# A change to a kernel

A Trainium2 kernel in raw Bass. Each change is traced through the code before it is run; then its result is given, and at the end why.

## The inputs

From the reference program:

~~~python
kernel_name = 'mk_vit_tower_cls_d1_tok_img768_r4_33856c'
~~~

The reference program's inputs, by name, type and shape:

~~~text
x: float32 [64, 224, 224, 3]
cls_tok: float32 [1, 1, 192]
L0_tok_W: float32 [3840, 192]
L0_tok_b: float32 [192]
L0_attn_ww1: float32 [2304, 192]
L0_attn_ww2: float32 [192, 768]
L0_attn_bb2: float32 [192]
L0_attn_sx1: float32 []
L0_attn_zx1: float32 []
L0_attn_sw1: float32 []
L0_attn_zw1: float32 []
L0_attn_sq: float32 []
L0_attn_zq: float32 []
L0_attn_sk: float32 []
L0_attn_zk: float32 []
L0_attn_sa: float32 []
L0_attn_za: float32 []
L0_attn_sv: float32 []
L0_attn_zv: float32 []
L0_attn_sx2: float32 []
L0_attn_zx2: float32 []
L0_attn_sw2: float32 []
L0_attn_zw2: float32 []
L0_ffn_w_in: float32 [1024, 192]
L0_ffn_g_in: float32 [192]
L0_ffn_w_out: float32 [192, 512]
L0_ffn_g_out: float32 [512]
~~~

## The kernel

This version passes the check below. Parts that the changes do not touch are left out, as marked.

~~~python
import concourse.bass as bass
from concourse import mybir
from contextlib import ExitStack
def vit_tower_kernel(nc, xt, w_tok, tok_b, cls_tok, w1t, w2t, bb2, quant, w_in_t, g_in, w_out_t, g_out,
                     h_res, x_int, z_row, out):
    fp32, bf16, i16, i32 = mybir.dt.float32, mybir.dt.bfloat16, mybir.dt.int16, mybir.dt.int32
    ALU = mybir.AluOpType
    ACT = mybir.ActivationFunctionType
    AX = mybir.AxisListType
    B, N, D = out.shape
    HEADS, DH = 12, 64
    INNER = HEADS * DH
    KH = D // 2
    TOK = [(0, 128), (128, N - 128)]
    R1 = N - 128
# ... lines 16 to 18 left out
    HID = g_out.shape[0]
    PACK = 6
    LN_EPS, RMS_EPS, Q_EPS = 1e-5, 1e-6, 1e-5
    SX1, ZX1, SW1, ZW1, SQ, ZQ, SK, ZK, SA, ZA, SV, ZV, SX2, ZX2, SW2, ZW2 = range(16)
    ctx = ExitStack()
    with ctx:
        def sb(name, shape, dt):
            return ctx.enter_context(nc.sbuf_tensor(name, shape, dt))
        def sem(name):
            return ctx.enter_context(nc.semaphore(name))
        def wait(eng, s, value):
            if isinstance(value, int) and value <= 0:
                return
            eng.wait_ge(s, value)
        def wait_apart(eng, s, value):
            wait(eng, s, value)
            if not isinstance(value, int):
                eng.sem_inc(s_apart[eng.engine], 1)
        psum = ctx.enter_context(nc.psum_tensor("psum", [128, 8, 512], fp32))
        ident = sb("ident", [128, 128], bf16)
# ... lines 39 to 41 left out
        inv = sb("inv", [128, 16], fp32)
        zi = sb("zi", [128, 16], i32)
        zr = sb("zr", [128, 16], fp32)
        lo = sb("lo", [128, 16], fp32)
        hi = sb("hi", [128, 16], fp32)
        prod = sb("prod", [128, 8], fp32)
        fac = sb("fac", [128, 8], fp32)
        F_Q, F_K, F_V, F_EXP, F_O, F_Y = range(6)
        tokb = sb("tokb", [128, D], fp32)
        bb2b = sb("bb2b", [128, D], fp32)
        ginb = sb("ginb", [128, D], fp32)
        goutb = sb("goutb", [128, HID], fp32)
# ... lines 54 to 63 stand in the diff
        wmix = big[:, NR + NF:NR + NF + ND].rearrange("p (a b c) -> p a b c", a=2, b=2)
        xring = big[:, o_x:o_h].rearrange("p (a b) -> p a b", a=PACK)
        hb, hp = [big[:, o_h + k * NH:o_h + (k + 1) * NH].rearrange("p (a b c) -> p a b c", a=2, b=PACK)
# ... lines 67 to 70 left out
        rstd = sb("rstd", [128, PACK], fp32)
        rs = sb("rs", [128, 2, PACK], fp32)
        xi = big[:, o_xi:o_xb].bitcast(i16).rearrange("p (a b) -> p a b", a=PACK)
# ... lines 74 to 90 stand in the diff
        ex = big[:, 0:6 * HN].rearrange("p (i t h n) -> p i t h n", i=3, t=2, h=HEADS)
        zb = big[:, 6 * HN:8 * HN].rearrange("p (i h n) -> p i h n", i=2, h=HEADS)
        o_pt, n_pt = 8 * HN, 2 * HEADS * (N + 1)
        pT = big[:, o_pt:o_pt + n_pt].bitcast(bf16).rearrange("p (i t h n) -> p i t h n", i=2, t=2, h=HEADS)
# ... lines 95 to 97 left out
        sa_hot = sb("sa_hot", [128, 3, 32], fp32)
        pi = sb("pi", [128, 2, HEADS, N + 1], i16)
        oi = sb("oi", [128, 2, 6, N], i16)
        ob = sb("ob", [128, 6, N + 1], bf16)
        att = sb("att", [128, 2, 2, D], fp32)
        s_quant = sem("quant_loaded")
        s_apart = {e: sem(f"waited_{n}") for n, e in enumerate(
# ... lines 105 to 108 left out
        s_stepp = sem("pool_constant_step")
# ... lines 110 to 115 left out
        s_x = [sem(f"x_loaded_{s}") for s in range(PACK)]
# ... lines 117 to 121 left out
        s_rstd = sem("rstd_ready")
        s_rs = sem("rstd_over_s_ready")
        s_xi = sem("x_int16_ready")
# ... lines 125 to 133 stand in the diff
        s_exp = sem("exp_done")
        s_zsum = sem("softmax_summed")
        s_pad = sem("softmax_sum_padded")
        s_zt = sem("softmax_sum_turned")
# ... lines 138 to 142 left out
        s_pb = sem("probs_quantised")
        s_ob = sem("heads_quantised")
        s_added = [sem(f"attention_added_{p}") for p in range(2)]
# ... lines 146 to 174 left out
        def folds():
            for c in range(KC):
                halves = [(2 * c + half) // 3 for half in range(2)]
                parts = [(0, 128)] if c not in MIXED else [(0, 64), (64, 128)]
                for (p0, p1), quadrant in zip(parts, halves):
# ... lines 180 to 190 left out
                    yield both, wraw[p0:p1, c, 0, :], by_none
                    yield w[2], both, by_col
                    yield col, both, by_row
# ... lines 194 to 224 stand in the diff
            return [(-1, 1), (0, 0)], [(B - 1, (B - 1) % 2), (B, B % 2)]
# ... lines 226 to 238 stand in the diff
        st3 = sb("st3", [128, 2, 2, 6], fp32)
        mv3 = sb("mv3", [128, 2, 2, 2], fp32)
        zc = sb("zc", [128, 2, 2, D], fp32)
# ... lines 242 to 244 left out
        xflat = xring[:, :, :].rearrange("p a b -> p (a b)")
        yg = xflat[:, 0:4 * HID].rearrange("p (a b c) -> p a b c", a=2, b=2)
        silu, yy = [xflat[:, 2 * k * HID:2 * (k + 1) * HID].rearrange("p (a b) -> p a b", a=2) for k in (2, 3)]
# ... lines 248 to 254 stand in the diff
        def val(which, par, k, rows, n=None):
            return pt[0:rows, which, par, k, 0:n]
        def pair_of(t):
            def pair(lag):
# ... lines 259 to 271 left out
                step(t, t % 2)
        def pair_rows(dram, j, rows, n):
            return dram[bass.ds(j * 256, rows * n), :].rearrange("(a p) d -> p a d", p=rows)
# ... lines 275 to 281 stand in the diff
            img = dram[half * HB:(half + 1) * HB, :, :]
            if along_x:
                return img[:, bass.ds(t0, 4), :]
            return img[:, t0:t0 + 3 * GRID + 1:GRID, :]
        @block.sync
        def _(sp):
            sp.dma_start(wraw[:, :, :, :], w_tok).then_inc(s_wraw, 16)
            sp.dma_start(sc[:, :], quant.partition_broadcast(128)).then_inc(s_quant, 16)
# ... lines 290 to 295 stand in the diff
                    sp.dma_start(xring[:, s, :], xt[bass.ds(PACK * i + s, 1), :, :]
                                 .rearrange("a p n -> p (a n)")).then_inc(s_x[s], 16)
            load_pack(0)
            with sp.Fori(1, P_IN) as i:
                load_pack(i)
            for i in range(P_IN, LAST):
                load_pack(i)
# ... lines 303 to 316 stand in the diff
                    for g in range(3):
                        sp.dma_start(z_row[g, :, :], zinv[g:128:32, 0:N]).then_inc(s_zrow, 16)
                    wait_apart(sp, s_zrow, 48 * b)
                    wait_apart(sp, s_pi, 2 * b - 4)
                    for g in range(3):
# ... lines 322 to 328 stand in the diff
            def pair_step(t, par):
                if at := pair_of(t)(0):
                    r, n = at
                    wait_apart(sp, s_t["zc"], t - 1)
                    sp.dma_start(tin[0:r, par, 0:n, :], pair_rows(h_att, t, r, n)).then_inc(s_t3[par], 16)
            over_pairs(sp, pair_step)
            for p in range(2):
                sp.wait_ge(s_t3o[p], loads_of(NPAIR - 1 - (NPAIR - 1 - p) % 2, p))
# ... lines 337 to 343 stand in the diff
                act.wait_ge(s_xb, i + 1)
                act.wait_ge(s_hp, i + 1)
                for s in range(PACK):
                    g, half = s // 2, s % 2
# ... lines 348 to 351 left out
            def load_weight(n):
                w = (w1t, w2t, w_in_t, w_out_t)[n]
                wait(act, s_stage_free, n)
# ... lines 355 to 361 left out
            for i in range(PEEL, LAST):
                if (i - PEEL) in (0, 1, 3):
                    load_weight((0, 1, 3).index(i - PEEL) + 1)
                border = [(0, 1, True), (GRID - 1, 1, True), (1, 0, False), (1, GRID - 1, False)]
                store_pack(i, i % 2, *((i + 1, 1, True) if i < P_IN else border[i - P_IN]))
# ... lines 367 to 373 stand in the diff
                act.dma_start(dram[:, 0, :], src[0:B, 0, 2, :]).then_inc(s_st1[0], 16)
            def added(image, par):
# ... lines 376 to 415 stand in the diff
            factor = {}
            for k, name in ((F_Q, "q"), (F_K, "k"), (F_V, "v"), (F_EXP, "exp"), (F_O, "o"), (F_Y, "y")):
                factor[k] = act.alloc_register("factor_" + name)
                act.reg_load(factor[k], fac[0:1, k:k + 1].bitcast(i32))
            def image_step(b, par, tri):
                n = 0
                for u in range(U1):
                    U = U1 * b + u
                    if exists(b, 0):
                        g, t, r = u // 2, u % 2, TOK[u % 2][1]
                        act.wait_ge(s_scores, U + 1)
                        wait(act, s_pi, 2 * b - 5 + t)
                        act.activation(ex[0:r, tri, t, 4 * g:4 * g + 4, :].rearrange("p (a h) n -> p a h n", a=2),
                                       psum[0:r, 2 * t:2 * t + 2, 0:2 * N]
                                       .rearrange("p a (h n) -> p a h n", h=2), ACT.Exp,
                                       scale=factor[F_EXP]).then_inc(s_exp, 1)
# ... lines 432 to 435 left out
            def pair_step(t, par):
                pair, oth = pair_of(t), 1 - par
# ... lines 438 to 449 left out
                if at := pair(3):
                    r, n = at
                    for a in range(n):
                        act.wait_ge(s_t["hid"], 2 * (t - 3) + a + 1)
                        wait(act, s_t["y"], 2 * (t - 4) + a + 1)
                        act.activation(silu[0:r, a, :], psum[0:r, 2 * a + 1, :], ACT.Silu,
                                       scale=pt[0:r, 0, oth, F_, a:a + 1]).then_inc(s_t["silu"], 1)
                if at := pair(4):
# ... lines 458 to 460 left out
                    for a in range(n):
                        ins = act.activation(yi3[0:r, a, :], yg[0:r, par, a, :], ACT.Copy,
                                             scale=pt[0:r, 1, par, S_, a:a + 1])
# ... lines 464 to 502 left out
        def _(pool):
# ... lines 504 to 507 left out
            pool.wait_ge(s_stepp, 4)
            nc.gpsimd.affine_select(out=ident[:, :], in_=ident[:, :], compare_op=ALU.not_equal, fill=1.0,
                                    base=0, pattern=[[-1, 128]], channel_multiplier=1).then_inc(s_stepp, 1)
            pool.wait_ge(s_wraw, 16)
            for count, (dst, one, two) in enumerate(folds()):
                if two is None:
                    pool.wait_ge(s_weff0, 4)
                    nc.gpsimd.tensor_copy(dst, one).then_inc(s_weffe, 1)
                else:
                    nc.gpsimd.tensor_tensor(dst, one, two, ALU.add).then_inc(s_weffe, 1)
# ... lines 518 to 520 left out
            def pack_factors(i, par, k, s0, s1, r):
# ... lines 522 to 530 left out
                if not isinstance(i, int) or i > 1:
                    wait_apart(pool, s_st1[par], 16 * PACK * (i - par))
# ... lines 533 to 537 left out
            with pool.Fori(0, LAST // 2 - 1) as i:
                for par in range(2):
                    pack_factors(2 * i + 2 + par, par, 2 * i + 2 + par, 0, PACK, 128)
# ... lines 541 to 552 stand in the diff
                if at := pair(4):
                    r, n = at
                    wait_apart(pool, s_t["square"], t - 3)
                    wait_apart(pool, s_t["y_factors"], t - 5)
                    g.tensor_scalar(val(1, par, MS, r, n), val(1, par, T_, r, n), 1.0 / HID, RMS_EPS,
                                    ALU.mult, ALU.add).then_inc(s_t["yms"], 1)
# ... lines 559 to 561 left out
                if at := pair(0):
# ... lines 563 to 565 left out
                    g.tensor_scalar(val(0, par, MS, r, n), mv3[0:r, par, 0:n, 1], 1.0 + RMS_EPS,
                                    LN_EPS * RMS_EPS, ALU.mult, ALU.add).then_inc(s_t["vareps"], 1)
# ... lines 568 to 570 left out
                if at := pair(3):
                    r, n = at
                    for a in range(n):
                        pool.wait_ge(s_t["y"], 2 * (t - 3) + a + 1)
                        if a == 0:
                            wait(pool, s_t["yi"], t - 4)
# ... lines 577 to 580 left out
        def _(dve):
            v = nc.vector
            dve.wait_ge(s_wraw, 16)
            for k in range(1, 5):
                v.tensor_tensor(weff[:, 0, :, :], wraw[:, :, 0, :] if k == 1 else weff[:, 0, :, :],
                                wraw[:, :, k, :], ALU.add).then_inc(s_weff0, 1)
# ... lines 587 to 589 left out
            def const(ins):
                ins.then_inc(s_step, 1)
                n[0] += 1
                dve.wait_ge(s_step, n[0])
# ... lines 594 to 607 left out
            const(v.tensor_tensor(col(fac, F_O), col(prod, 2), col(inv, SX2), ALU.mult))
            const(v.tensor_tensor(col(fac, F_Y), col(sc, SX2), col(sc, SW2), ALU.mult))
            dve.wait_ge(s_bias, 80)
# ... lines 611 to 617 stand in the diff
            const(v.memset(sa_hot[:, :, :], 0.0))
            for g in range(3):
                const(v.tensor_copy(sa_hot[:, g, g:g + 1], col(sc, SA)))
            def clip(dst, src, s, r, which):
                return v.tensor_scalar(dst, src, lo[0:r, which:which + 1], hi[0:r, which:which + 1],
                                       ALU.max, ALU.min)
            def slot_stats(k, s, par, r, tile=None):
                if tile is None:
                    v.tensor_copy(hb[0:r, par, s, :], clsb[0:r, :]).then_inc(s_h, 1)
                else:
                    dve.wait_ge(s_emb, tile + 1)
                    v.tensor_tensor(hb[0:r, par, s, :], psum[0:r, s, 0:D], tokb[0:r, :], ALU.add).then_inc(s_h, 1)
                dve.wait_ge(s_h, k + 1)
                v.bn_stats(st[0:r, s, :], hb[0:r, par, s, :]).then_inc(s_st, 1)
            def quantise(i, par, k, s0, s1, r):
                dve.wait_ge(s_rs, k + 1)
                for s in range(s0, s1):
                    ins = v.tensor_scalar(xi[0:r, s, :], hb[0:r, par, s, :], mv[0:r, par, s, 0:1],
                                          rs[0:r, par, s:s + 1], ALU.subtract, ALU.mult)
                ins.then_inc(s_xi, 1)
# ... lines 638 to 644 stand in the diff
                for s in range(PACK):
                    slot_stats(PACK * i + s, s, par, 128, PACK * i + s)
                wait_apart(dve, s_st, PACK * (i + 1))
# ... lines 648 to 657 left out
            def quantise_weight(n, rows, cols, dst, scale, low, high):
                v.tensor_scalar(stage_i[0:rows, 0:cols], stage[0:rows, 0:cols], scale, None, ALU.mult)\
                    .then_inc(s_stage_free, 1)
                dve.wait_ge(s_stage_free, n + 1)
                v.tensor_scalar(dst, stage_i[0:rows, 0:cols], low, high, ALU.max, ALU.min).then_inc(s_wq, 1)
# ... lines 663 to 665 left out
            def ternary_weight(n, k, rows, cols, dst):
# ... lines 667 to 672 left out
                quantise_weight(n, rows, cols, dst, wsc[0:rows, k:k + 1], -1.0, 1.0)
            for n_w, i in enumerate(range(PEEL, LAST)):
                pack_step(i, i % 2)
# ... lines 676 to 683 stand in the diff
                elif n_w == 2:
                    ternary_sum(0, KH, 4 * HID)
                elif n_w == 3:
# ... lines 687 to 695 left out
            v.bn_aggr(mv[0:B, 0, 2, :], st[0:B, 2, :]).then_inc(s_mv, 1)
# ... lines 697 to 703 left out
            v.memset(psum[:, 4, N:NZ], 1.0).then_inc(s_pad, 1)
            quantise(LAST, 0, LAST, 2, 3, B)
            quantise(LAST, 0, LAST + 1, 0, 2, 128)
            def image_step(b, par, tri):
                nxt = 1 - par
                def clip_probs(image, ip, t):
                    r = TOK[t][1]
                    dve.wait_ge(s_pi, 2 * image + t + 1)
                    wait(dve, full["o"], 3 * (image - 1))
                    clip(pT[0:r, ip, t, :, 0:N], pi[0:r, t, :, 0:N], None, r, ZA).then_inc(s_pb, 1)
                def normalise(image, ip, it, t):
                    r = TOK[t][1]
                    dve.wait_ge(s_zb, 48 * (image + 1))
                    dve.wait_ge(s_exp, U1 * (image + 1))
                    wait(dve, s_pb, 2 * image + t - 1)
# ... lines 719 to 735 stand in the diff
                    dve.wait_ge(s_zt, b)
                    wait(dve, s_zinv, b - 1)
                    v.reciprocal(zti[:, :, 0:3], zt[:, :, 0:3]).then_inc(s_zti, 1)
# ... lines 739 to 757 stand in the diff
                x = "xy"[which]
                step, done = s_t[x + "_step"], s_t[x + "_factors"]
                V = lambda k: val(which, par, k, r, n)
                if phase == 0:
                    dve.wait_ge(s_t[x + "_rms"], j + 1)
                    wait(dve, s_t["y_amax" if which else "amax"], j + 1)
# ... lines 764 to 775 left out
            def pair_step(t, par):
                pair, oth = pair_of(t), 1 - par
# ... lines 778 to 783 left out
                def centre(a):
                    if (at := pair(0)) and a < at[1]:
                        r, n = at
                        if a == 0:
                            dve.wait_ge(s_t["mean_var"], t + 1)
                            wait(dve, s_t["xi"], t - 1)
                        ins = v.scalar_tensor_tensor(zc[0:r, par, a, :], tin[0:r, par, a, :],
# ... lines 791 to 839 left out
                if at := pair(5):
# ... lines 841 to 845 left out
                    for a in range(n):
                        ins = v.scalar_tensor_tensor(oo[0:r, oth, a, :], psum[0:r, 6, a * D:(a + 1) * D],
# ... lines 848 to 864 left out
        def _(pe):
            mm = nc.tensor.matmul
            def tile(s, cls, p0, r):
                for c in range(KC):
                    last = mm(psum[p0:p0 + r, s, 0:D], xring[:, s, c * 128 + p0:c * 128 + p0 + r],
                              weight_of(cls, c), start=(c == 0), stop=(c == KC - 1))
                return last
            def pack(i, cls):
                for s in range(PACK):
                    pe.wait_ge(s_x[s], 16 * (i + 1))
                    wait(pe, s_h, PACK * (i - 1) + s + 1)
# ... lines 876 to 880 left out
            for n, cls in enumerate([TOP, BOTTOM, LEFT, RIGHT]):
                pe.wait_ge(s_weffe, FOLDS)
                pack(P_IN + n, cls)
                if n % 2 == 1:
                    k = n // 2
                    rows = KH if k == 0 else 128
# ... lines 887 to 889 left out
            for s, pair in enumerate(CORNERS):
                pe.wait_ge(s_x[s], 16 * N_PACKS)
                pe.wait_ge(s_h, PACK * (LAST - 1) + s + 1)
                for side, cls in enumerate(pair):
                    last = tile(s, cls, side * B, B)
                last.then_inc(s_emb, 1)
# ... lines 896 to 987 stand in the diff
                    r, n = at
                    pe.wait_ge(s_t["xT_read"], t - 2)
                    for a in range(n):
                        wait(pe, s_t["y"], 2 * (t - 4) + a + 1)
                        for half in (1, 0):
                            for c in range(2):
                                last = mm(psum[0:r, 2 * a + half, :], zT3[:, oth, a, c, 0:r],
                                          winb[:, c, half * HID:(half + 1) * HID],
                                          start=(c == 0), stop=(c == 1))
                        last.then_inc(s_t["hid"], 1)
                if at := pair(2):
                    r, n = at
                    pe.wait_ge(s_t["xb"], t - 1)
                    wait(pe, s_t["xT_read"], t - 2)
                    dst = psum[0:KH, 4, :].bitcast(bf16)[:, 0:512].rearrange("p (a c n) -> p a c n", a=2, c=2)
                    for a in range(n):
                        for c in range(2):
                            last = nc.tensor.transpose(dst[:, a, c, 0:r], zb3[0:r, a, c * KH:(c + 1) * KH],
                                                       ident[0:r, 0:r])
                    last.then_inc(s_t["xT_summed"], 1)
                if at := pair(5):
                    r, n = at
                    pe.wait_ge(s_t["yb"], t - 4)
                    wait(pe, s_t["yT_read"], t - 5)
                    dst = psum[:, 5, :].bitcast(bf16).rearrange("p (a c n) -> p a c n", a=2, c=4)
                    for a in range(n):
                        for c in range(4):
                            last = nc.tensor.transpose(dst[:, a, c, 0:r], yb3[0:r, a, c * 128:(c + 1) * 128],
                                                       ident[0:r, 0:r])
                    last.then_inc(s_t["yT_summed"], 1)
                if at := pair(5):
                    r, n = at
                    pe.wait_ge(s_t["yT_read"], t - 4)
                    wait(pe, s_t["o_ready"], t - 5)
                    for a in range(n):
                        for c in range(4):
                            last = mm(psum[0:r, 6, a * D:(a + 1) * D], yT3[:, a, c, 0:r], woutb[:, c, :],
                                      start=(c == 0), stop=(c == 3))
                    last.then_inc(s_t["o_summed"], 1)
            over_pairs(pe, pair_step)
def kernel(**inputs):
# ... lines 1029 to 1032 left out
    B, IMG, _, C = x.shape
    P, G = 16, 14
    D = inputs["L0_tok_W"].shape[1]
# ... lines 1036 to 1043 left out
    xt = np.concatenate(tiles).reshape(98, 128, 6, 128).transpose(0, 3, 2, 1).reshape(98, 128, 768)
    w = np.asarray(inputs["L0_tok_W"]).reshape(2, P // 2, 2, P // 2, 5, C, D).transpose(0, 2, 1, 3, 5, 4, 6)
    w = w.reshape(6, 128, 5, D).transpose(1, 0, 2, 3)
# ... lines 1047 to 1056 stand in the diff
        "w_out_t": halves(np.asarray(inputs["L0_ffn_w_out"]), 128), "g_out": inputs["L0_ffn_g_out"],
    }
    arrays = {k: np.ascontiguousarray(a) for k, a in arrays.items()}
    nc = bacc.Bacc("TRN2", target_bir_lowering=False, num_devices=1)
    aps = [nc.dram_tensor(k, a.shape, mybir.dt.from_np(a.dtype), kind="ExternalInput").ap()
# ... lines 1062 to 1068 stand in the diff
    r = run_bass_kernel_spmd(nc, [arrays], core_ids=[0])
    return r.results[0]["out"]
~~~

## The check

Each version is built for the chip and then run in the instruction-level simulator with its race detector on. The run must end, and the outputs must be finite and agree with the reference within bounds. A version can fail by a data race, a semaphore race, a deadlock, NaN or inf, wrong values, a read of memory that it has not written, or a refusal by the build. The simulator fills memory that was never written with NaN and refuses most reads of bytes that still belong to an earlier tile. The race detector takes semaphore waits and drains, with what follows from them, as order. Queue order serves between TensorE's matmuls and transposes, except in the row-tile case below; on another engine it does not order a compute instruction's write after an earlier compute instruction's read, whatever the distance. It also counts as data races, when nothing orders them, two engines on one PSUM bank and 32-partition quadrant, reads included; two matmuls from different row tiles of one tiling mode into one bank and quadrant; and two Pool instructions in which different Q7 cores both read or both write the same 16 partitions, the cores being counted from each operand's start partition. A wait on an engine's compute instruction covers its earlier compute instructions. Most reads of SBUF or PSUM bytes last written under another tensor's name are refused, padding included.

## Change 1, to the kernel above

~~~diff
--- before.py
+++ after.py
@@ -54,10 +54,10 @@
         clsb = sb("clsb", [B, D], fp32)
         NR, NF, ND = KC * 5 * D, 4 * KC * D, 4 * D
         NX, NH = PACK * KC * 128, 2 * PACK * D
-        NI = PACK * D // 2
+        NI, XW = PACK * D // 2, 256
         o_x, o_h = NR + NF + ND, NR + NF + ND + NX
         o_xi, o_xb = o_h + 2 * NH, o_h + 2 * NH + NI
-        o_st = o_xb + NH // 2
+        o_st = o_xb + PACK * XW
         big = sb("big", [128, o_st + 3 * INNER], fp32)
         wraw = big[:, 0:NR].rearrange("p (a b c) -> p a b c", a=KC, b=5)
         weff = big[:, NR:NR + NF].rearrange("p (a b c) -> p a b c", a=4, b=KC)
@@ -74,17 +74,17 @@
         xb = big[:, o_xb:o_st].bitcast(bf16).rearrange("p (a b c) -> p a b c", a=2, b=PACK)
         stage = big[:, 0:NR]
         stage_i = big[:, o_st:o_st + 3 * INNER].bitcast(i16)
-        w1b = sb("w1b", [KH, 2, 3 * INNER], bf16)
+        w1b = sb("w1b", [128, 2, 3 * INNER], bf16)
         w2b = sb("w2b", [128, KC, D], bf16)
         winb = sb("winb", [KH, 2, 2 * HID], bf16)
         woutb = sb("woutb", [128, 4, D], bf16)
         wsum = sb("wsum", [128, 2], fp32)
         wdeq = sb("wdeq", [128, 2], fp32)
         wsc = sb("wsc", [128, 2], fp32)
-        xq = sb("xq", [128, 2, 2, D], bf16)
-        xT = sb("xT", [KH, 2, N], bf16)
-        qki = sb("qki", [128, 12, N], i16)
-        qkb = sb("qkb", [128, 2, 12, N + 1], bf16)
+        NT16 = (N + 15) // 16 * 16
+        xT = sb("xT", [128, 2, 2, 2, NT16], bf16)
+        qki = sb("qki", [128, 6, 2, N], i16)
+        qkb = sb("qkb", [128, 2, 12, 2, N + 1], bf16)
         vi = sb("vi", [128, 2, 2, INNER], i16)
         vb = sb("vb", [128, 3, 2, INNER], bf16)
         HN, NZ = HEADS * N, 224
@@ -125,9 +125,10 @@
         s_xb = sem("x_quantised")
         s_hp = sem("h_plus_bias_ready")
         s_st1 = [sem(f"stage1_stored_{p}") for p in range(2)]
-        s_xq = [sem(f"xq_loaded_{p}") for p in range(2)]
-        full = {k: sem(f"{k}_summed") for k in ("xt", "qk", "v", "o", "y")}
-        evac = {k: sem(f"{k}_read") for k in ("xt", "qk", "v", "o", "y")}
+        s_xpad = sem("x_rows_padded")
+        s_xT = [sem(f"xT_loaded_{p}") for p in range(4)]
+        full = {k: sem(f"{k}_summed") for k in ("qk", "v", "o", "y")}
+        evac = {k: sem(f"{k}_read") for k in ("qk", "v", "o", "y")}
         s_qkb = sem("qk_quantised")
         s_vb = sem("v_quantised")
         s_scores = sem("scores_summed")
@@ -194,31 +195,27 @@
                     for dst, src in same:
                         yield dst, src, None
         FOLDS = len(list(folds()))
-        SLOTS = [[("v", 3, 0), ("xt", 0, 1)],
-                 [("o", 0, -3), ("qk", 0, 1), ("qk", 1, 1)],
-                 [("o", 1, -3), ("qk", 2, 1), ("qk", 3, 1)],
-                 [("o", 2, -3), ("qk", 4, 1), ("qk", 5, 1)],
-                 [("v", 0, 1), ("v", 1, 1)],
-                 [("v", 2, 1), ("y", 0, -3), ("y", 1, -3)]]
+        SLOTS = [[("qk", 0, 2), ("qk", 1, 2)],
+                 [("qk", 2, 2), ("qk", 3, 2), ("o", 0, -3)],
+                 [("qk", 4, 2), ("qk", 5, 2)],
+                 [("v", 0, 1), ("v", 1, 1), ("o", 1, -3)],
+                 [("v", 2, 1), ("v", 3, 1)],
+                 [("y", 0, -4), ("o", 2, -3)]]
+        def pair_base(b):
+            return b - b % 2 + 2
         PIECES = [p for slot in SLOTS for p in slot]
-        PER = {"xt": 1, "qk": 6, "v": 4, "o": 3, "y": 2}
+        FIRST = [sum(len(slot) for slot in SLOTS[:u]) for u in range(6)]
+        PER = {"qk": 6, "v": 4, "o": 3, "y": 1}
         NP = len(PIECES)
         def exists(b, d):
-            return not isinstance(b, int) or 0 <= b + d < B
-        def nth(kind, k, image):
-            return PER[kind] * image + k + 1
-        def bank_of(n):
-            return 5 + (n % 3 if n < NP - 1 else 1)
+            return 0 <= b + d < B
+        def bank_of(b, n):
+            return 5 + (NP * (b + 2) + n) % 3
         def before(b, n):
-            back, m = 0, n - 1
-            while back < 3:
-                if m < 0:
-                    back, m = back + 1, m + NP
-                bb = b - back
-                kind, k, d = PIECES[m]
-                if bank_of(m) == bank_of(n) and exists(bb, d) and not (isinstance(bb, int) and bb < -1):
-                    return kind, nth(kind, k, bb + d)
-                m -= 1
+            for m in range(NP * b + n - 1, -3 * NP, -1):
+                kind, k, d = PIECES[m % NP]
+                if bank_of(m // NP, m % NP) == bank_of(b, n) and exists(m // NP, d):
+                    return kind, PER[kind] * (m // NP + d) + k + 1
             return None
         ORD = [0, 2, 1, 3]
         def images():
@@ -226,13 +223,14 @@
         U1 = 6
         def has_unit(b, u):
             d = u // U1
-            return exists(b, d) and not (isinstance(b, int) and b + d < 0)
+            return exists(b, d)
         NT = B * N // 128
         RT = B * N - NT * 128
         NPAIR = NT // 2 + 1
         LAGS = 7
         UNROLL = 4
         h_att = h_res.rearrange("b n d -> (b n) d")
+        x_rows = x_int[0:B * N, :].rearrange("(b n) d -> b n d", b=B)
         out = out.rearrange("b n d -> (b n) d")
         tin = sb("tin", [128, 2, 2, D], fp32)
         tres = sb("tres", [128, 2, 2, D], fp32)
@@ -248,7 +246,7 @@
         ysq = sb("ysq", [128, HID], bf16)
         yi3 = sb("yi3", [128, 2, HID], i16)
         yb3 = sb("yb3", [128, 2, HID], bf16)
-        yT3 = sb("yT3", [128, 2, 4, 128], bf16)
+        yT3 = xflat[:, 8 * HID:8 * HID + 512].bitcast(bf16).rearrange("p (a c n) -> p a c n", a=2, c=4)
         oo = sb("oo", [128, 2, 2, D], fp32)
         pt = sb("pt", [128, 2, 2, 8, 2], fp32)
         MS, RMS, MAX, T_, A127, INV, S_, F_ = range(8)
@@ -275,7 +273,7 @@
         def loads_of(j, par):
             return 16 * ((j - par) // 2 + 1) if isinstance(j, int) else 8 * (j - par) + 16
         def over_images(eng, step):
-            for b in range(-1, B + 3):
+            for b in range(-2, B + 4):
                 step(b, b % 2, b % 3)
         def dst_rows(dram, y, x, half, along_x):
             t0 = 1 + y * GRID + x
@@ -290,6 +288,8 @@
             for dst, src in ((tokb, tok_b), (bb2b, bb2), (ginb, g_in), (goutb, g_out)):
                 sp.dma_start(dst[:, :], src.partition_broadcast(128)).then_inc(s_bias, 16)
             sp.dma_start(clsb[:, :], cls_tok.partition_broadcast(B)).then_inc(s_bias, 16)
+            sp.wait_ge(s_stepp, 4)
+            sp.dma_start(x_int[B * N:B * N + 16, :], vi[0:16, 0, 0, 0:XW].bitcast(bf16)).then_inc(s_xpad, 16)
             def load_pack(i, last=False):
                 for s in range(2 if last else PACK):
                     wait_apart(sp, s_emb, PACK * i + s - PACK + 1)
@@ -303,14 +303,14 @@
             load_pack(LAST, last=True)
             for p in range(2):
                 sp.wait_ge(s_st1[p], STORED[p])
-            def load_xq(image, par):
-                for t, (t0, r) in enumerate(TOK):
-                    sp.dma_start(xq[0:r, par, t, :], x_int[bass.ds(image, 1), t0:t0 + r, :]
-                                 .rearrange("a n d -> (a n) d")).then_inc(s_xq[par], 16)
+            sp.wait_ge(s_xpad, 16)
+            def load_xT(image):
+                sp.dma_start_transpose(xT[:, image // 2 % 2, :, image % 2, :], x_int[image * N:image * N + NT16, :])\
+                  .then_inc(s_xT[image % 4], 16)
             def image_step(b, par, tri):
-                if exists(b, 2):
-                    wait_apart(sp, full["xt"], b + 1)
-                    load_xq(b + 2, par)
+                if exists(b, 4):
+                    wait_apart(sp, full["v"], 4 * (b + 1))
+                    load_xT(b + 4)
                 if has_unit(b, -U1):
                     wait_apart(sp, s_zinv, b)
                     wait_apart(sp, s_zb, 48 * (b - 1))
@@ -322,7 +322,8 @@
                         sp.dma_start(zb[:, 1 - par, 4 * g:4 * g + 4, :].rearrange("p h n -> p (h n)"),
                                      z_row[g, :, :].rearrange("h n -> (h n)").partition_broadcast(128))\
                           .then_inc(s_zb, 16)
-            load_xq(0, 0)
+            for image in range(2):
+                load_xT(image)
             over_images(sp, image_step)
             for p in range(2):
                 sp.wait_ge(s_added[p], 32 * (B // 2))
@@ -337,7 +338,7 @@
         @block.scalar
         def _(act):
             def store(par, y, x, half, s, along_x):
-                for src, dram in ((hp, h_res), (xb, x_int)):
+                for src, dram in ((hp, h_res), (xb, x_rows)):
                     act.dma_start(dst_rows(dram, y, x, half, along_x),
                                   src[:, par, s, :]).then_inc(s_st1[par], 16)
             def store_pack(i, par, y, x, along_x):
@@ -367,7 +368,7 @@
             act.wait_ge(s_xb, LAST + 2)
             act.wait_ge(s_hp, LAST + 2)
             corners = [(0, 0), (0, GRID - 1), (GRID - 1, 0), (GRID - 1, GRID - 1)]
-            for src, dram in ((xb, x_int), (hp, h_res)):
+            for src, dram in ((xb, x_rows), (hp, h_res)):
                 for c, (y, x) in enumerate(corners):
                     p0 = (c % 2) * B
                     act.dma_start(dram[:, 1 + y * GRID + x, :], src[p0:p0 + B, 0, c // 2, :]).then_inc(s_st1[0], 16)
@@ -376,40 +377,34 @@
                 return 32 * ((image - par) // 2) if isinstance(image, int) else 16 * (image - par)
             def read_piece(b, par, n):
                 kind, k, d = PIECES[n]
-                if not exists(b, d) or (isinstance(b, int) and b + d < 0):
+                if not exists(b, d):
                     return
-                im, bank = b + d, bank_of(n)
-                act.wait_ge(full[kind], nth(kind, k, im))
-                if kind == "xt":
-                    wait(act, full["v"], 4 * im)
-                    src = psum[0:KH, bank, :].bitcast(bf16)[:, 0:2 * (N + 1)]\
-                        .rearrange("p (c n) -> p c n", c=2)[:, :, 0:N]
-                    act.activation(xT[:, :, :], src, ACT.Copy).then_inc(evac[kind], 1)
-                elif kind == "qk":
-                    if k in (0, 3):
-                        wait(act, s_qkb, 2 * im - 1 + k // 3)
-                    act.activation(qki[:, 2 * k:2 * k + 2, :], psum[:, bank, 0:2 * N]
+                im, bank = b + d, bank_of(b, n)
+                ip = im % 2
+                act.wait_ge(full[kind], PER[kind] * im + k + 1)
+                if kind == "qk":
+                    if k == 0:
+                        wait(act, s_qkb, b + 2)
+                    act.activation(qki[:, k, :, :], psum[:, bank, 0:2 * N]
                                    .rearrange("p (c n) -> p c n", c=2), ACT.Copy,
-                                   scale=factor[F_Q if k < 3 else F_K])\
+                                   scale=factor[(F_Q, F_K)[b % 2]])\
                        .then_inc(evac[kind], 1)
                 elif kind == "v":
                     t, half = k // 2, k % 2
                     r, W = TOK[t][1], INNER // 2
                     if k == 0:
                         wait(act, s_vb, im - 1)
-                    act.activation(vi[0:r, par if d == 0 else 1 - par, t, half * W:(half + 1) * W], psum[0:r, bank, 0:W], ACT.Copy,
+                    act.activation(vi[0:r, ip, t, half * W:(half + 1) * W], psum[0:r, bank, 0:W], ACT.Copy,
                                    scale=factor[F_V]).then_inc(evac[kind], 1)
                 elif kind == "y":
-                    r = TOK[k][1]
-                    ip = par if d % 2 == 0 else 1 - par
-                    if not isinstance(im, int) or im > 1:
+                    if im > 1:
                         wait(act, s_added[ip], added(im, ip))
-                    act.activation(att[0:r, ip, k, :], psum[0:r, bank, 0:D], ACT.Copy,
-                                   scale=factor[F_Y]).then_inc(evac[kind], 1)
+                    act.activation(att[:, ip, :, :], psum[:, bank, 0:2 * D].rearrange("p (t d) -> p t d", t=2),
+                                   ACT.Copy, scale=factor[F_Y]).then_inc(evac[kind], 1)
                 else:
                     if k == 0:
                         wait(act, s_ob, im - 1)
-                    act.activation(oi[:, par if d % 2 == 0 else 1 - par, 2 * k:2 * k + 2, :], psum[:, bank, 0:2 * N]
+                    act.activation(oi[:, ip, 2 * k:2 * k + 2, :], psum[:, bank, 0:2 * N]
                                    .rearrange("p (c n) -> p c n", c=2), ACT.Copy,
                                    scale=factor[F_O]).then_inc(evac[kind], 1)
             act.wait_ge(s_step, CONST_STEPS)
@@ -541,12 +536,11 @@
             pack_factors(LAST, 0, LAST, 2, 3, B)
             pack_factors(LAST, 0, LAST + 1, 0, 2, 128)
             def image_step(b, par, tri):
-                if has_unit(b, -3 * U1):
-                    nxt = 1 - par
+                if has_unit(b, -4 * U1):
+                    wait_apart(pool, evac["y"], b - 3)
                     for t, (t0, r) in enumerate(TOK):
-                        wait_apart(pool, evac["y"], 2 * b - 5 + t)
-                        pool.dma_start(h_res[bass.ds(b - 3, 1), t0:t0 + r, :].rearrange("a n d -> (a n) d"),
-                                       att[0:r, nxt, t, :], accum_op=ALU.add).then_inc(s_added[nxt], 16)
+                        pool.dma_start(h_res[bass.ds(b - 4, 1), t0:t0 + r, :].rearrange("a n d -> (a n) d"),
+                                       att[0:r, par, t, :], accum_op=ALU.add).then_inc(s_added[par], 16)
             over_images(pool, image_step)
             def pair_step(t, par):
                 pair, oth, g = pair_of(t), 1 - par, nc.gpsimd
@@ -611,7 +605,7 @@
             dve.wait_ge(s_stepp, 5)
             const(v.memset(fac[:, 6:8], 0.0))
             const(v.memset(prod[:, 3:8], 0.0))
-            const(v.memset(qkb[:, :, :, N:N + 1], 0.0))
+            const(v.memset(qkb[:, :, :, :, N:N + 1], 0.0))
             const(v.memset(ob[:, :, N:N + 1], 0.0))
             const(v.memset(pt[...], 0.0))
             const(v.memset(zti[:, :, :], 0.0))
@@ -638,7 +632,8 @@
                 dve.wait_ge(s_xi, k + 1)
                 if not isinstance(i, int) or i > 1:
                     wait(dve, s_st1[par], 16 * PACK * (i - par))
-                clip(xb[0:r, par, s0:s1, :], xi[0:r, s0:s1, :], None, r, ZX1).then_inc(s_xb, 1)
+                clip(xb[0:r, par, s0:s1, 0:D], xi[0:r, s0:s1, :], None, r, ZX1)
+                clip(xb[0:r, par, s0:s1, D:XW], xi[0:r, s0:s1, 128:D], None, r, ZX1).then_inc(s_xb, 1)
             def pack_step(i, par):
                 if not isinstance(i, int) or i > 1:
                     dve.wait_ge(s_hp, i - 1)
@@ -676,8 +671,8 @@
                 if n_w in (0, 1, 2, 4):
                     dve.wait_ge(s_stage_in, 16 * ((0, 1, 2, 4).index(n_w) + 1))
                 if n_w == 0:
-                    quantise_weight(0, KH, 6 * INNER, w1b[:, :, :].rearrange("p c n -> p (c n)"),
-                                    inv[0:KH, SW1:SW1 + 1], lo[0:KH, ZW1:ZW1 + 1], hi[0:KH, ZW1:ZW1 + 1])
+                    quantise_weight(0, 128, 6 * INNER, w1b[:, :, :].rearrange("p c n -> p (c n)"),
+                                    inv[:, SW1:SW1 + 1], lo[:, ZW1:ZW1 + 1], hi[:, ZW1:ZW1 + 1])
                 elif n_w == 1:
                     quantise_weight(1, 128, KC * D, w2b[:, :, :].rearrange("p c n -> p (c n)"),
                                     inv[:, SW2:SW2 + 1], lo[:, ZW2:ZW2 + 1], hi[:, ZW2:ZW2 + 1])
@@ -719,17 +714,18 @@
                     v.tensor_tensor(pi[0:r, t, :, 0:N], ex[0:r, it, t, :, :], zb[0:r, ip, :, :],
                                     ALU.mult).then_inc(s_pi, 1)
                 def clip_qk(half):
-                    dve.wait_ge(evac["qk"], 6 * (b + 1) + 3 * (half + 1))
-                    wait(dve, s_scores, 6 * b)
-                    clip(qkb[:, nxt, 6 * half:6 * half + 6, 0:N], qki[:, 6 * half:6 * half + 6, :], None,
+                    e = pair_base(b)
+                    dve.wait_ge(evac["qk"], 6 * (b + 3))
+                    wait(dve, s_scores, U1 * (e - 2))
+                    clip(qkb[:, e // 2 % 2, 6 * half:6 * half + 6, :, 0:N].rearrange("p c i n -> p (c i) n"),
+                         qki[:, :, :, :].rearrange("p c i n -> p (c i) n"), None,
                          128, (ZQ, ZK)[half]).then_inc(s_qkb, 1)
+                if has_unit(b, -3 * U1):
+                    clip_probs(b - 3, nxt, 1)
                 if has_unit(b, -U1):
                     dve.wait_ge(evac["v"], 4 * b)
                     wait(dve, full["o"], 3 * (b - 3))
                     clip(vb[:, (tri + 2) % 3, :, :], vi[:, nxt, :, :], None, 128, ZV).then_inc(s_vb, 1)
-                if has_unit(b, -3 * U1):
-                    clip_probs(b - 3, nxt, 1)
-                if has_unit(b, -U1):
                     dve.wait_ge(s_zsum, b)
                     wait(dve, s_zti, b - 1)
                     v.transpose(zt[:, :, :].rearrange("p a b -> p (a b)"), psum[:, 4, 0:NZ]).then_inc(s_zt, 1)
@@ -739,19 +735,16 @@
                     dve.wait_ge(s_zti, b)
                     wait(dve, s_zrow, 48 * (b - 1))
                     v.transpose(zinv[:, :], zti[:, :, :].rearrange("p a b -> p (a b)")).then_inc(s_zinv, 1)
+                if has_unit(b, -4 * U1):
+                    dve.wait_ge(evac["o"], 3 * b - 9)
+                    wait(dve, full["y"], b - 4)
+                    clip(ob[:, :, 0:N], oi[:, par, :, :], None, 128, ZX2).then_inc(s_ob, 1)
                 if has_unit(b, -2 * U1):
                     normalise(b - 2, par, (tri + 1) % 3, 0)
-                if exists(b, 1):
-                    clip_qk(0)
+                if exists(b, 2):
+                    clip_qk(b % 2)
                 if has_unit(b, -2 * U1):
                     clip_probs(b - 2, par, 0)
-                if exists(b, 1):
-                    clip_qk(1)
-                if has_unit(b, -3 * U1):
-                    dve.wait_ge(evac["o"], 3 * b - 6)
-                    wait(dve, full["y"], 2 * b - 6)
-                    clip(ob[:, :, 0:N], oi[:, nxt, :, :], None, 128, ZX2).then_inc(s_ob, 1)
-                if has_unit(b, -2 * U1):
                     normalise(b - 2, par, (tri + 1) % 3, 1)
             over_images(dve, image_step)
             def factor(phase, which, j, par, r, n):
@@ -896,92 +889,97 @@
             pe.wait_ge(s_h, PACK * LAST + 3)
             pe.wait_ge(s_wq, 4)
             pe.wait_ge(s_pad, 1)
-            def product(b, par, tri, n):
+            def part(b, kind, k):
+                if kind == "qk":
+                    ch = (6 * (b % 2) + k) * 128
+                    return slice(0, 128), 2 * N, w1b[:, :, ch:ch + 128], xT[:, pair_base(b) // 2 % 2, :, :, 0:N]
+                (t0, r), W, im = TOK[k // 2], INNER // 2, b + 1
+                c0 = 2 * INNER + k % 2 * W
+                return slice(0, r), W, xT[:, im // 2 % 2, :, im % 2, t0:t0 + r], w1b[:, :, c0:c0 + W]
+            def projections(b, u):
+                kind, k, d = SLOTS[u][0]
+                if not exists(b, d):
+                    return
+                pair = [(bank_of(b, FIRST[u] + i), *part(b, kind, k + i)) for i in range(2)]
+                for im in (pair_base(b), pair_base(b) + 1) if kind == "qk" else (b + 1,):
+                    pe.wait_ge(s_xT[im % 4], 16 * (im // 4 + 1))
+                for i, (bank, rows, n, left, right) in enumerate(pair):
+                    if prior := before(b, FIRST[u] + i):
+                        wait(pe, evac[prior[0]], prior[1])
+                    mm(psum[rows, bank, 0:n], left[:, 0], right[:, 0], start=True, stop=False)
+                for i, (bank, rows, n, left, right) in enumerate(pair):
+                    half = slice(i * DH, (i + 1) * DH)
+                    last = mm(psum[rows, bank, 0:n], left[half, 1], right[half, 1], start=False, stop=True)
+                last.then_inc(full[kind], 2)
+            def out_projection(b, n):
                 kind, k, d = PIECES[n]
-                if not exists(b, d) or (isinstance(b, int) and b + d < 0):
+                if not exists(b, d):
                     return
-                im, bank = b + d, bank_of(n)
-                ip = par if d % 2 == 0 else 1 - par
+                im, bank = b + d, bank_of(b, n)
                 if prior := before(b, n):
                     wait(pe, evac[prior[0]], prior[1])
-                if kind == "xt":
-                    pe.wait_ge(s_xq[ip], xq_count(im, ip))
-                    dst = psum[0:KH, bank, :].bitcast(bf16)[:, 0:2 * (N + 1)]\
-                        .rearrange("p (c n) -> p c n", c=2)
-                    for c in range(2):
-                        for t, (t0, r) in enumerate(TOK):
-                            last = nc.tensor.transpose(dst[:, c, t0:t0 + r],
-                                                       xq[0:r, ip, t, c * KH:(c + 1) * KH], ident[0:r, 0:r])
-                elif kind == "qk":
-                    if k == 0:
-                        pe.wait_ge(evac["xt"], im + 1)
-                    for j in range(2):
-                        ch = (2 * k + j) * 128
-                        for c in range(2):
-                            last = mm(psum[:, bank, j * N:(j + 1) * N], w1b[:, c, ch:ch + 128], xT[:, c, :],
-                                      start=(c == 0), stop=(c == 1))
-                elif kind == "v":
-                    t, half = k // 2, k % 2
-                    t0, r = TOK[t]
-                    W = INNER // 2
-                    for c in range(2):
-                        last = mm(psum[0:r, bank, 0:W], xT[:, c, t0:t0 + r],
-                                  w1b[:, c, 2 * INNER + half * W:2 * INNER + (half + 1) * W],
-                                  start=(c == 0), stop=(c == 1))
-                elif kind == "o":
-                    it = (tri + d) % 3
-                    pe.wait_ge(s_pb, 2 * im + 2)
-                    pe.wait_ge(s_vb, im + 1)
-                    for c in range(2):
-                        for t, r in ((0, 128), (1, R1)):
-                            for i in range(2):
-                                head, j = 4 * k + 2 * c + i, 4 * k + ORD.index(2 * c + i)
-                                last = mm(psum[i * DH:(i + 1) * DH, bank, c * N:(c + 1) * N],
-                                          vb[0:r, it, t, head * DH:(head + 1) * DH], pT[0:r, ip, t, j, 0:N],
-                                          start=(t == 0), stop=(t == 1))
-                else:
-                    pe.wait_ge(s_ob, im + 1)
-                    t0, r = TOK[k]
+                pe.wait_ge(s_ob, im + 1)
+                for t, (t0, r) in enumerate(TOK):
                     for c in range(6):
-                        last = mm(psum[0:r, bank, 0:D], ob[:, c, t0:t0 + r], w2b[:, c, :],
+                        last = mm(psum[0:r, bank, t * D:(t + 1) * D], ob[:, c, t0:t0 + r], w2b[:, c, :],
                                   start=(c == 0), stop=(c == 5))
                 last.then_inc(full[kind], 1)
-            def xq_count(image, par):
-                return 32 * ((image - par) // 2 + 1) if isinstance(image, int) else 16 * (image - par) + 32
+            def weighted_values(b, tri, n):
+                kind, k, d = PIECES[n]
+                if not exists(b, d):
+                    return
+                im, bank = b + d, bank_of(b, n)
+                if prior := before(b, n):
+                    wait(pe, evac[prior[0]], prior[1])
+                pe.wait_ge(s_pb, 2 * im + 2)
+                pe.wait_ge(s_vb, im + 1)
+                for c in range(2):
+                    for t, r in ((0, 128), (1, R1)):
+                        for i in range(2):
+                            head, j = 4 * k + 2 * c + i, 4 * k + ORD.index(2 * c + i)
+                            last = mm(psum[i * DH:(i + 1) * DH, bank, c * N:(c + 1) * N],
+                                      vb[0:r, (tri + d) % 3, t, head * DH:(head + 1) * DH],
+                                      pT[0:r, im % 2, t, j, 0:N], start=(t == 0), stop=(t == 1))
+                last.then_inc(full[kind], 1)
+            def scores(b, par, u):
+                if exists(b, 1 if u == 5 else 0):
+                    w, im = (u + 1) % U1, b if u < 5 else b + 1
+                    qk = qkb[:, im // 2 % 2, :, im % 2, :]
+                    t0, r = TOK[w % 2]
+                    if u == 5:
+                        pe.wait_ge(s_qkb, pair_base(b - 1) + 2)
+                    wait(pe, s_exp, U1 * b + u)
+                    for i in range(4):
+                        head, po = 4 * (w // 2) + i, (i % 2) * DH
+                        c = head // 2
+                        last = mm(psum[0:r, 2 * (w % 2) + i % 2, (i // 2) * N:(i // 2 + 1) * N],
+                                  qk[po:po + DH, 6 + c, t0:t0 + r], qk[po:po + DH, c, 0:N],
+                                  start=True, stop=True)
+                    last.then_inc(s_scores, 1)
+            def sums(b, tri, u):
+                for w in ((u - 2) % U1, (u - 1) % U1) if has_unit(b, u - 1) else ():
+                    image, it, t, r = ((b, tri) if u else (b - 1, (tri + 2) % 3)) + (w % 2, TOK[w % 2][1])
+                    pe.wait_ge(s_exp, U1 * image + w + 1)
+                    if w == 0:
+                        wait(pe, s_zt, image)
+                    for j in range(4):
+                        last = mm(psum[32 * j:32 * j + 32, 4, 0:N], sa_hot[0:r, w // 2, :],
+                                  ex[0:r, it, t, 4 * (w // 2) + j, :], start=(w == 0), stop=(w == 5))
+                    if w == 5:
+                        last.then_inc(s_zsum, 1)
             def image_step(b, par, tri):
-                n = 0
                 for u in range(U1):
-                    U = U1 * b + u
-                    product(b, par, tri, n)
-                    n += 1
-                    if exists(b, 1 if u == 5 else 0):
-                        w, ip = (u + 1) % U1, par if u < 5 else 1 - par
-                        t0, r = TOK[w % 2]
-                        if u == 5:
-                            pe.wait_ge(s_qkb, 2 * b + 4)
-                        wait(pe, s_exp, U)
-                        for i in range(4):
-                            head, po = 4 * (w // 2) + i, (i % 2) * DH
-                            c = head // 2
-                            last = mm(psum[0:r, 2 * (w % 2) + i % 2, (i // 2) * N:(i // 2 + 1) * N],
-                                      qkb[po:po + DH, ip, 6 + c, t0:t0 + r], qkb[po:po + DH, ip, c, 0:N],
-                                      start=True, stop=True)
-                        last.then_inc(s_scores, 1)
-                    for w in ((u - 2) % U1, (u - 1) % U1) if u % 2 == 0 and has_unit(b, u - 1) else ():
-                        image, it, t, r = ((b, tri) if u else (b - 1, (tri + 2) % 3)) + (w % 2, TOK[w % 2][1])
-                        pe.wait_ge(s_exp, U1 * image + w + 1)
-                        if w == 0:
-                            wait(pe, s_zt, image)
-                        for j in range(4):
-                            last = mm(psum[32 * j:32 * j + 32, 4, 0:N], sa_hot[0:r, w // 2, :],
-                                      ex[0:r, it, t, 4 * (w // 2) + j, :], start=(w == 0), stop=(w == 5))
-                        if w == 5:
-                            last.then_inc(s_zsum, 1)
-                    for _ in SLOTS[u][1:]:
-                        product(b, par, tri, n)
-                        n += 1
+                    if u < 5:
+                        projections(b, u)
+                    else:
+                        out_projection(b, FIRST[u])
+                    scores(b, par, u)
+                    if u % 2 == 0:
+                        sums(b, tri, u)
+                    else:
+                        weighted_values(b, tri, FIRST[u + 1] - 1 if u < 5 else NP - 1)
             over_images(pe, image_step)
-            pe.wait_ge(evac["y"], 2 * B)
+            pe.wait_ge(evac["y"], B)
             def pair_step(t, par):
                 pair, oth = pair_of(t), 1 - par
                 if at := pair(3):
@@ -1047,10 +1045,12 @@
     def halves(a, p):
         n, k = a.shape
         return a.T.reshape(k // p, p, n).transpose(1, 0, 2).reshape(p, k // p * n)
+    w1 = np.asarray(inputs["L0_attn_ww1"]).T
+    w1t = np.concatenate([w1[0:128], np.concatenate([w1[128:192], w1[128:192]])], axis=1)
     names = ["sx1", "zx1", "sw1", "zw1", "sq", "zq", "sk", "zk", "sa", "za", "sv", "zv", "sx2", "zx2", "sw2", "zw2"]
     arrays = {
         "xt": xt, "w_tok": w, "tok_b": inputs["L0_tok_b"], "cls_tok": np.asarray(inputs["cls_tok"]).reshape(D),
-        "w1t": halves(np.asarray(inputs["L0_attn_ww1"]), 96), "w2t": halves(np.asarray(inputs["L0_attn_ww2"]), 128),
+        "w1t": w1t, "w2t": halves(np.asarray(inputs["L0_attn_ww2"]), 128),
         "bb2": inputs["L0_attn_bb2"],
         "quant": np.stack([np.asarray(inputs["L0_attn_" + n]).reshape(()) for n in names]),
         "w_in_t": halves(np.asarray(inputs["L0_ffn_w_in"]), 96), "g_in": inputs["L0_ffn_g_in"],
@@ -1062,7 +1062,7 @@
            for k, a in arrays.items()]
     N = G * G + 1
     h_res = nc.dram_tensor("h_res", (B, N, D), mybir.dt.float32, kind="Internal").ap()
-    x_int = nc.dram_tensor("x_int", (B, N, D), mybir.dt.bfloat16, kind="Internal").ap()
+    x_int = nc.dram_tensor("x_int", (B * N + 16, 256), mybir.dt.bfloat16, kind="Internal").ap()
     z_row = nc.dram_tensor("z_row", (3, 4, N), mybir.dt.float32, kind="Internal").ap()
     out = nc.dram_tensor("out", (B, N, D), mybir.dt.float32, kind="ExternalOutput").ap()
     vit_tower_kernel(nc, *aps, h_res, x_int, z_row, out)
~~~

### Trace

1. Inventory.
 - Layout: `XW` = 256, `o_st` moves, `xb` widens, `w1b` takes 128 partitions, `xq` goes, and `xT`, `qki`, `qkb` take pair layouts.
 - Semaphores: `s_xpad` and `s_xT[4]` replace `s_xq` and the xt pair.
 - `SLOTS`, `PER`, `bank_of`, `before` are rewritten. `x_rows` is new, and `yT3` becomes a view of `xflat`.
 - `over_images` runs b = -2..B+3.
 - SP gains padding and transposing loads. Act stores to `x_rows` and reads new pieces. Pool's accumulate runs at lag 4.
 - DVE gets a double clip, a new `clip_qk` and a new order. PE's `product` is split into five functions.
 - Host: `w1t` is duplicated and `x_int` becomes (B*N+16, 256).

2. Sizes. D=192, KC=6, INNER=768, HID=512, N=197, and 98·128/196 gives B=64. `big`: NR 5760, NR+NF+ND 11136, o_h 15744, o_xi 20352, o_xb 20928, o_st 22464, end 24768 words = 99072 bytes. Is there room?
 - Constants and biases about 5824, `big` 99072, the four weights 17152 (122048). `xT` 3328, `qki` 4728, `qkb` 19008, `vi` 6144, `vb` 9216 (164472).
 - z tiles about 2688, `sa_hot` 384, `pi` 9504, `oi` 4728, `ob` 2376, `att` 3072 (187224). `tin`, `tres`, `zc` 9216, lines 242-244 about 3584, `ysq`, `yi3`, `yb3` 5120, `oo` 3072, small tiles about 800.
 - The sum is near 209000 against about 208 KiB. It fits by about 4 KB; the unseen tiles are estimated from their uses.

3. `xb` and `x_int`. The clips write columns 0:192 and then `D:XW` from `128:D`, so columns 192..255 repeat 128..191. The increment sits on the second clip, and its wait covers the first. Stores send all 256 columns to `x_rows`, so every image byte is written. Image 63 reads rows 12411..12618, 11 past B*N = 12608 minus one; the 16 padding rows cover them. Their source is `vi[0:16,0,0,0:XW]`, after `s_stepp` 4. Lines 504-507, which should clear `vi`, are left out. `clip(vb..., vi[:, nxt, :, :]...)` already needs rows 69..127 of t=1 written, which agrees with a clear. SP waits `s_xpad` and both `STORED` counts before any transposing load.

4. Transposing load legality. bf16, 208 rows (a multiple of 16), 256 columns. Destination steps are 416 and 832 bytes, both multiples of 32. All transposes issue from SP, a single stream, so the Trainium skill's DMA page hazard of two transposing streams does not arise. `xT[p, slot, c, image]` holds x column c·128+p. For c=1 both halves hold x[128:192], and `w1t` duplicates w1[128:192] the same way. The contraction is therefore 128 + 64 with either half: correct.

5. Is an `xT` slot overwritten early? At step b SP waits v ≥ 4(b+1), then loads image b+4 into image b's slot. v of image b is issued at PE step b-1. qk for its pair base e runs at e-2 and e-1, both before that v. Trips: b=-2 and b=-1 load 2 and 3 with no wait; b=0 loads 4 after v ≥ 4; b=59 loads 63 after v ≥ 240. Each `s_xT[im%4]` carries one load in flight, since image b was awaited by PE first.

6. Bank order. FIRST = [0,2,5,7,10,12], NP=14. `FIRST[u+1]-1` gives 4, 9, and NP-1 is 13: the three o pieces; 12 is y. Bank is 5+(14(b+2)+n)%3, so any piece waits for the one three back, if it exists. By hand: n=2 waits for previous o2; n=3 for qk0; n=7 for o0; n=8 for qk4; n=13 for v2; next n=1 for y. Each is read by Act in an earlier unit whose exp needs scores PE has already issued and `s_pi` 2b-5+t from DVE. No cycle appears here.

7. Row tiles. Could `left[half, 1]` put two row tiles in one bank? i=0 uses partitions 0:64 into one bank, i=1 uses 64:128 into the next bank. The first matmuls are full 128-row tiles, another tiling mode. When a later piece reuses the bank with the other half, PE waits `evac`, which follows `full`, which sits on the last matmul of the pair. Closed.

8. The counts: `last.then_inc(full[kind], 2)`. Act waits 6im+k+1; the count reaches 6im+2 after the first pair, satisfying k=0 and k=1 with both groups complete. The Trainium skill states compute semaphores by 1; whether 2 is refused is not shown by the printed lines. The increments all come from PE in order, so no wait is ambiguous.

9. `clip_qk`. Step b waits evac qk 6(b+3), the end of im=b+2. It then waits scores 6(e-2), covering images up to e-3, the slot's last users. Act's k=0 waits `s_qkb` ≥ b+2: steps -2..b-1, exactly. PE at u=5 needs base(b+1)+2: for b=-1, 2; for b=0, 2; for b=1, 4; all due by step b.

10. DVE order at step b: clip_probs(b-3,1), vb, z turn, ob(b-4), normalise, clip_qk, clip_probs(b-2,0), normalise.
 - PE's o0 at u1 needs `s_pb` 2(b-3)+2, the first entry.
 - Sums at u2 need `s_zt` b; the z turn needs only PE's u0 sums. y at u5 needs `s_ob` b-3; ob waits evac o 3b-9 and full y b-4, both from step b-1.
 - Act's v waits `s_vb` b, the second entry. `s_zb` 48(b-1) comes from SP step b-1, whose v wait is met at PE step b-2.
 - Nothing waits on its own future.

11. y in one bank. t=0 uses columns 0:192, t=1 columns 192:384, one after the other. The second `start` clears bits, not data (the Trainium skill's PSUM page), so the finished t=0 survives. Act reads all 128 rows, including rows 69..127 of the second half, not written by y. Are they ever written? At b=-2 the qk pieces fill columns 0:394 on 128 rows of all three banks, so they are finite, and Pool sends only `att[0:r]`. Pool waits evac y b-3 for image b-4, parity `par`. Act waits `s_added` before reuse.

12. `yT3` at xflat 4096..4608 ends exactly at NX and misses yg, silu and yy. It lies over old `zb`; the last `zb` read precedes pi, o, y, `s_added`, SP's tin load and so Act's write. Same tensor `big`, so the name rule holds.

13. Operand shapes. The qk moving operand is [128,2,197] against a flat output of 394 columns, under 512 and equal in count. Both halves start at matching partitions. In `clip_qk` the `qkb` view merges (c i) with step 198 and the `qki` view with step 197. The `qkb` memset has four free dims. All look legal.

14. Weighing. No race, cycle or wrong index was found. The remaining doubts are the builder, on an increment of 2 and the flat output shape, and the hidden `vi` clear. The riskiest new access is the transposing load into a reused `xT` slot, closed by `wait_apart(sp, full["v"], 4 * (b + 1))`. The version is expected to pass.

Verdict before the run: it passes the check (chance of passing: 78 in 100).

### Result

The version passed the check. It also gave the right result on a Trainium2 chip.

## Why change 1 passed

A near version failed with a semaphore race:

~~~text
SemaphoreRace: PE (I-9815) waits for semaphore $133 xT_loaded_0 >= 16, which can be met by SP (I-193) (incremented it to 16) and also by SP (I-195) (incremented it to 32): on hardware the wait may pass after either.
~~~

From that version to this one:

~~~diff
--- before.py
+++ after.py
@@ -127,5 +127,5 @@
         s_st1 = [sem(f"stage1_stored_{p}") for p in range(2)]
         s_xpad = sem("x_rows_padded")
-        s_xT = [sem(f"xT_loaded_{p}") for p in range(2)]
+        s_xT = [sem(f"xT_loaded_{p}") for p in range(4)]
         full = {k: sem(f"{k}_summed") for k in ("qk", "v", "o", "y")}
         evac = {k: sem(f"{k}_read") for k in ("qk", "v", "o", "y")}
@@ -307,5 +307,5 @@
             def load_xT(image):
                 sp.dma_start_transpose(xT[:, image // 2 % 2, :, image % 2, :], x_int[image * N:image * N + NT16, :])\
-                  .then_inc(s_xT[image % 2], 16)
+                  .then_inc(s_xT[image % 4], 16)
             def image_step(b, par, tri):
                 if exists(b, 4):
@@ -903,5 +903,5 @@
                 pair = [(bank_of(b, FIRST[u] + i), *part(b, kind, k + i)) for i in range(2)]
                 for im in (pair_base(b), pair_base(b) + 1) if kind == "qk" else (b + 1,):
-                    pe.wait_ge(s_xT[im % 2], 16 * (im // 2 + 1))
+                    pe.wait_ge(s_xT[im % 4], 16 * (im // 4 + 1))
                 for i, (bank, rows, n, left, right) in enumerate(pair):
                     if prior := before(b, FIRST[u] + i):
~~~

The easiest place to break was the count on the transposing loads. SP issues images 0 and 1 before `image_step`. It then issues images 2 and 3 at b = -2 and -1, where `wait_apart(sp, full["v"], 4 * (b + 1))` has -4 and 0 and so waits for nothing. Four loads can therefore be in flight.

In the near version, `s_xT[image % 2]` put images 0 and 2 on `xT_loaded_0`. PE's wait for 16 could be met by either; I-193 and I-195 are likely those two loads. The Trainium skill's page on DMA gives the same rule: increments of two DMAs in flight on one semaphore can fill each other's count, so each in-flight slot needs its own.

With `s_xT[image % 4]`, image b's semaphore is next used by image b+4, and `load_xT(b + 4)` follows the wait for 4(b+1). Those v matmuls come after PE's `pe.wait_ge(s_xT[im % 4], 16 * (im // 4 + 1))` for image b. So one load per semaphore is outstanding, and the same wait keeps the `xT` bytes from being overwritten early: image b's qk pieces and its v are all done by then.

The trace in hindsight. Step 5 decided it: it found that images 2 and 3 load with no wait, and closed on one load in flight per `s_xT[im%4]`, which is the real reason.

Step 9 writes "PE at u=5 needs base(b+1)+2" where the code has `pair_base(b - 1) + 2`. This holds if base(b+1) means the first image of the pair that holds image b+1, and its values 2, 2, 4 for b = -1, 0, 1 are those of the code; read as a call, `pair_base(b + 1) + 2` would give 4, 4, 6.

Step 1 is wrong that `product` is split into five functions: it gives way to `part`, `projections`, `out_projection` and `weighted_values`, while `scores` and `sums` come out of PE's `image_step`.

Step 3 rested on left-out lines for the clear of `vi`, step 2 on estimates for unseen tiles, and step 6 on Act's order, partly left out. The pass settles that the build takes `then_inc(full[kind], 2)` and the flat 394-column output, that the space suffices, and that the padding source was accepted.

To carry over. When a change prefetches DMA loads further ahead, count how many can be outstanding before the first effective wait, and check that no two of them increment one semaphore with a wait for the lower count.
